# A change to a kernel

A Trainium2 kernel in Tile. Each change is traced through the code before it is run; then its result is given, and at the end why.

## The inputs

From the reference program:

~~~python
kernel_name = 'mk_conv_preact_d2_conv_nchw48_42d280'
~~~

The reference program's inputs, by name, type and shape:

~~~text
x: float32 [1, 48, 256, 256]
L0_conv_w_qkv: float32 [144, 48]
L0_conv_w_dw: float32 [144, 1, 3, 3]
L0_conv_temperature: float32 [8, 1, 1]
L0_conv_w_proj: float32 [48, 48]
L1_conv_Ws: float32 [3, 64, 64]
L1_conv_Hs: float32 [3, 64, 64]
L1_conv_Cs: float32 [3, 48, 48]
~~~

## The kernel

This version passes the check below. Parts that the changes do not touch are left out, as marked.

~~~python
import math
from contextlib import ExitStack
import concourse.bass as bass
import concourse.tile as tile
from concourse import mybir
from concourse._compat import with_exitstack
from concourse.masks import make_identity
F32 = mybir.dt.float32
F32R = mybir.dt.float32r
AF = mybir.ActivationFunctionType
ALU = mybir.AluOpType
AX = mybir.AxisListType
PSUM = bass.MemoryType.PSUM
DRAM = bass.MemoryType.DRAM
C = 48
H = W = 256
HALF = H // 2
P2 = 2 * C
SP3 = 4
PF = 128
KS = 4
KK = KS * KS
NH = 8
HD = C * KK // NH
NT = (H // KS) * (W // KS)
NBORDER = (H // KS + 2) * (W // KS + 2) - NT
EPS = 1e-5
TMAX = 60.0
CH = 7
CR = 9
HC = 3 * C // NH
NP1 = CH * HC
NZ = NP1 // 3
PX = W // KS
H0 = 2
M0 = H0 * HC
M1 = (NH - H0) * HC
GROUPS = [(0, H0), (H0, NH)]
NOT = 2
SR = 4
# ... lines 41 to 46 stand in the diff
    tc: tile.TileContext,
    x: bass.AP,
    w_qkvT: bass.AP,
    w_dw: bass.AP,
    temp: bass.AP,
    w_projT: bass.AP,
# ... lines 53 to 59 left out
):
    nc = tc.nc
    xc = x.rearrange("b c y x -> (b c) y x")
    oc = out.rearrange("b c y x -> (b c) y x")
    const = ctx.enter_context(tc.tile_pool(name="const", bufs=1))
    dram = ctx.enter_context(tc.tile_pool(name="dram", bufs=1, space=DRAM))
# ... lines 66 to 72 stand in the diff
    make_identity(nc, ident)
    plain = const.tile([128, 2], F32, name="plain")
    nc.vector.memset(plain[:, 0:1], 0.0)
    nc.vector.memset(plain[:, 1:2], 1.0)
    ones = const.tile([1, 1], F32, name="ones")
    nc.vector.memset(ones, 1.0)
    tb = const.tile([1, NH], F32, name="tb")
    nc.gpsimd.dma_start(out=tb, in_=temp.rearrange("h a b -> (a b) h"))
    rows_of = [[slice(s * 64 + k, (s + 1) * 64, SP3) for k in range(3)] for s in range(2)]
    plain = const.tile([128, 2], F32, name="plain")
    nc.vector.memset(plain[:, 0:1], 0.0)
    nc.vector.memset(plain[:, 1:2], 1.0)
    gm = const.tile([PF, PF], F32, name="gm")
    wq = const.tile([PF, 64], F32, name="wq")
    nc.vector.memset(wq, 0.0)
# ... lines 88 to 96 stand in the diff
        twice = ini.tile([C, 64 + C], F32, name="twice")
        nc.vector.memset(twice, 0.0)
        w48 = ini.tile([C, 3 * C], F32, name="w48")
        nc.gpsimd.dma_start(out=w48, in_=w_qkvT)
        g48 = ini.tile([C, C], F32, name="g48")
        nc.gpsimd.dma_start(out=g48, in_=gmat[0:C, 0:C])
        p48 = ini.tile([C, C], F32, name="p48")
        nc.gpsimd.dma_start(out=p48, in_=w_projT)
        unit = ident[:C, :C].rearrange("c (i k) -> c i k", k=3)
        for s in range(2):
# ... lines 107 to 109 left out
            nc.vector.tensor_copy(twice[:, s * 64 : s * 64 + C], ident[:C, :C])
        nc.vector.tensor_add(spread, one_half[:, 0], one_half[:, 1])
        def through(lhsT, rhs, more=()):
            ps = ips.tile([128, 512], F32, name="ips")
            ps = ps[: lhsT.shape[1], : rhs.shape[1]]
            pairs = [(lhsT, rhs), *more]
            for i, (a, b) in enumerate(pairs):
                nc.tensor.matmul(ps, lhsT=a, rhs=b, start=(i == 0), stop=(i + 1 == len(pairs)))
            return ps
        def by_head(w, h0, h1):
            return w.rearrange("p (z h e) -> p z h e", z=3, h=NH)[:, :, h0:h1]
        def mixed(w, n):
            return w[:, : n * HC].rearrange("p (h z e) -> p z h e", h=n, z=3)
        ps = through(spread, w48)
        nc.vector.tensor_copy(mixed(wq, H0), by_head(ps, 0, H0))
        ps = through(twice, w48)
        nc.vector.tensor_copy(mixed(wr, NH - H0), by_head(ps, H0, NH))
        nc.vector.tensor_copy(fold, through(one_half[:, 0], twice))
        gs = ini.tile([C, PF], F32, name="gs")
        nc.vector.tensor_copy(gs, through(g48, spread))
        nc.vector.tensor_copy(gm, through(spread, gs))
        wt = ini.tile([C, 2, P2], F32, name="wt")
        nc.vector.memset(wt, 0.0)
        ps = ips.tile([128, 512], F32, name="ips")
        nc.tensor.transpose(ps[:C, :C], p48, ident[:C, :C])
# ... lines 135 to 140 stand in the diff
            src = plain[:, int(value) : int(value) + 1].rearrange("p (u v) -> p u v", u=1)
            eng.copy(t, src.to_broadcast([128, a, b]))
# ... lines 143 to 156 stand in the diff
    rstd0 = const.tile([PF, 1], F32, name="rstd0")
# ... lines 158 to 167 stand in the diff
        pm = pspool.tile([PF, 1], F32, name="pm", tag="pstat")
        nc.tensor.matmul(pm, lhsT=gm, rhs=mv[:, 0:1], start=True, stop=True)
        behind()
        nc.vector.tensor_copy(mean, pm)
        d = pool.tile([PF, 1], F32, name="gsd")
        nc.vector.tensor_sub(d, mv[:, 0:1], mean)
        e = pool.tile([PF, 1], F32, name="gse")
        nc.vector.scalar_tensor_tensor(e, d, d, mv[:, 1:2], ALU.mult, ALU.add)
        pv = pspool.tile([PF, 1], F32, name="pv", tag="pstat")
        nc.tensor.matmul(pv, lhsT=gm, rhs=e, start=True, stop=True)
        behind()
# ... lines 179 to 181 left out
        nc.scalar.activation(g, f, AF.Sqrt)
        nc.vector.reciprocal(rstd, g)
    def both_halves(t, y, n):
        return [t[:, s * HALF + y : s * HALF + y + n, :] for s in range(2)]
    def begin(to, rows, engs, into=True):
        for k in range(3):
            for s in range(2):
                a, b = (to[rows_of[s][k]], rows[s][k::3])
                engs[s % len(engs)].dma_start(out=a if into else b, in_=b if into else a)
    order = [(3, 0), (3, 1), (2, 0), (2, 1), (1, 1), (1, 0), (0, 1), (0, 0)]
    def both_parts(t, k, y, n):
        yw, i = order[k]
        y += yw * WS + i * TP // PX * KS
        return [t[:, y + s * (WS // 2) : y + s * (WS // 2) + n, :] for s in range(2)]
    class Strip:
        def __init__(self, j):
            self.j = j
        def load(self):
            self.xs = cv.tile([64 + C, SR, W], F32, name="xs", bufs=2)
            for s, rows in enumerate(both_halves(xc, SR * self.j, SR)):
                nc.sync.dma_start(out=self.xs[s * 64 : s * 64 + C], in_=rows)
        def run(self, pool):
            self.ot = ots[self.j % len(ots)]
            for i in range(0, SR, 2):
                ps = pool.tile([128, 2, 512], F32, name="big")
                for s in range(2):
                    r = slice(s * 64, s * 64 + C)
                    nc.tensor.matmul(
                        ps[:M1, s, :],
# ... lines 211 to 215 left out
                nc.scalar.activation(
                    self.ot[:, :, i : i + 2, 1 : W + 1],
                    ps[:M1].rearrange("p s (a b) -> p s a b", a=2),
                    AF.Identity,
                    bias=bias[:M1, 1:2],
                )
        def store(self):
# ... lines 223 to 255 stand in the diff
                self.acc,
                self.pad[:, dy : dy + KS, dx : dx + W],
                dwt[:, self.h, tap : tap + 1],
                self.acc,
                ALU.mult,
# ... lines 261 to 267 stand in the diff
            nc.vector.tensor_reduce(self.ss, self.sq.rearrange("p a (x b) -> p x a b", b=KS), AX.XY, ALU.add)
# ... lines 269 to 284 stand in the diff
            z = self.pool.tile([NP1, PX], F32, name="z", bufs=self.bufs)
            nc.vector.tensor_mul(z, y, y)
            nc.vector.tensor_mul(z, z, n)
            nc.vector.scalar_tensor_tensor(z, z, -10.0 / 3.0, z, ALU.add, ALU.mult)
            nc.vector.scalar_tensor_tensor(y, z, 5.0, y, ALU.add, ALU.mult)
            nc.vector.tensor_mul(z, y, y)
            nc.vector.scalar_tensor_tensor(z, z, -0.5 * 0.375**2, n, ALU.mult, ALU.mult)
            nc.vector.scalar_tensor_tensor(y, z, 1.5, y, ALU.add, ALU.mult)
            nc.vector.tensor_scalar(y, y, nmul3[:, self.h : self.h + 1], nadd, ALU.mult, ALU.add)
            self.y = y
        def scale(self):
            acc = self.acc.rearrange("p a (x b) -> p a x b", b=KS)
            y = self.y.rearrange("p (u x v) -> p u x v", u=1, v=1).to_broadcast([NP1, KS, PX, KS])
            nc.vector.tensor_tensor(acc, acc, y, ALU.mult)
        def patches(self):
            self.o = self.pool.tile([NP1, KK, PX], F32, name="o", bufs=self.bufs)
            nc.scalar.copy(
                self.o.rearrange("p (a b) x -> p a b x", a=KS), self.acc.rearrange("p a (x b) -> p a b x", b=KS)
            )
        def high(self):
            self.oh = self.pool.tile([NP1, KK, PX], F32R, name="oh", bufs=self.bufs)
            nc.scalar.copy(self.oh, self.o)
        def low(self, eng=nc.vector):
            self.ol = self.pool.tile([NP1, KK, PX], F32R, name="ol", tag="t4", bufs=self.bufs)
            eng.tensor_sub(self.ol, self.o, self.oh.bitcast(F32))
        def store(self, parts=(0, 1, 2), eng=nc.gpsimd):
            px = slice(self.r * PX, (self.r + 1) * PX)
            for i in parts:
                p = slice(2 * NZ, NP1) if i == 2 else slice(0, 2 * NZ)
                eng.dma_start(
                    out=qkv[self.h][i].rearrange("z j (c k) n -> (z j c) k n", k=KK)[p, :, px],
                    in_=(self.o if i == 2 else (self.ol if i else self.oh).bitcast(F32))[p],
                )
# ... lines 318 to 346 stand in the diff
                nc.tensor.matmul(
                    ps[:, i, :],
                    lhsT=qt[:, r, q0 : q0 + 128],
                    rhs=kts[2 * j + i][:, r // 2, :],
                    start=(r == 0),
                    stop=(r == 2),
                )
    def depthwise_all(h):
        rows = [Depthwise(h, r) for r in range(CR + 1)]
        rows[0].load()
        for i, d in enumerate(rows):
            if i < CR:
                rows[i + 1].load()
            d.first()
            for t in range(1, 9):
# ... lines 362 to 408 stand in the diff
            for y in (0, H + 1):
                nc.gpsimd.dma_start(out=t[:, y, :], in_=zr[: (h1 - h0) * HC])
        xr = xnp.tile([PF, HALF, W], F32, name="xr")
        parts = [8, 24, 32, 32, 16, 8, 4, 4]
        st0 = cst.tile([PF, HALF * W // 512, 6], F32, name="st0")
        for i, LR in enumerate(parts):
            j = sum(parts[:i])
            fill(xr[:, j : j + LR, :], nc.vector if i in (0, 2) else nc.scalar)
            begin(xr[:, j : j + LR, :], both_halves(xc, j, LR), (nc.sync, nc.scalar))
        for j in range(0, HALF, 16):
            for i in range(0, 16, 2):
                nc.vector.bn_stats(st0[:, (j + i) // 2, :], xr[:, j + i : j + i + 2, :].rearrange("p a b -> p (a b)"))
        group_stats(st0, mean0, rstd0, cst, nps)
        for g, w in enumerate((wq, wr)):
            if g:
                both = cst.tile([64 + C, 2], F32, name="both")
                pf = nps.tile([64 + C, 2], F32, name="pf", tag="pstat")
# ... lines 426 to 429 left out
            m = w.shape[1]
            pb = nps.tile([128, 1], F32, name="pb0", tag="pstat")
            if g:
                nc.tensor.matmul(pb[:m], lhsT=w[:C], rhs=both[:C, 0:1], start=True, stop=True)
            for o in (0, 64) if g == 0 else ():
# ... lines 435 to 483 stand in the diff
                        y = c * QR + n * OR + i
                        nc.tensor.matmul(
                            ps[c * 64 : (c + 1) * 64, s, :],
                            lhsT=wq[r],
                            rhs=xr[r, y : y + 2, :].rearrange("p a b -> p (a b)"),
                            start=True,
# ... lines 490 to 496 stand in the diff
            for c in range(2):
# ... lines 498 to 503 stand in the diff
    NX = 3
    one = attention.enter_context(tc.tile_pool(name="one", bufs=2, space=PSUM))
    ots = [cv.tile([M1, 2, SR, W + 2], F32, name=f"ot{i}") for i in range(NOT)]
    def edges():
        for t in ots:
            nc.gpsimd.memset(t[:, :, :, 0:1], 0.0)
            nc.gpsimd.memset(t[:, :, :, W + 1 : W + 2], 0.0)
    with tc.If(nc.values_load(large) > 0):
        edges()
        with tc.tile_pool(name="sps", bufs=2, space=PSUM) as sps:
            for j in range(HALF // SR):
                w = Strip(j)
# ... lines 516 to 522 stand in the diff
        ) as mps:
            for h in range(NH):
                kts = []
                for m in range(NM):
                    kt = mk.tile([128, 2, 512], F32R, name="mkt")
                    load_keys(kt, h, m)
                    kts.append(kt)
                for nb in range(NB):
# ... lines 531 to 534 left out
                    for j in range(4):
                        ps = mps.tile([128, 2, 512], F32, name="mps")
                        logits(ps, qt, kts, nb % 2 * 128, j)
                        cut = mq.tile([128, 1024], F32, name="cut")
                        nc.vector.tensor_scalar(
                            cut, ps.rearrange("p a b -> p (a b)"), 1.0, 0.0, ALU.mult, ALU.max, accum_out=mx[:, j : j + 1]
                        )
# ... lines 542 to 549 stand in the diff
        NK = 4
        NS = 3
        LOADS = (1, 2, 4, 5, 7, 8)
        RP = TP // PX * KS
        NG = NB // G
        keys, queries, values, oaccs = {}, {}, {}, {}
        def load_key(h, m, eng=nc.sync):
            keys[h, m] = ah.tile([128, 2, 512], F32R, name="kt", bufs=14)
            load_keys(keys[h, m], h, m, eng)
        def load_query(h, g):
            queries[h, g] = ah.tile([128, 3, 256], F32R, name="qt", bufs=2)
# ... lines 561 to 567 stand in the diff
            for i in range(4):
                nc.tensor.transpose(ps[:, i, :], values[h, m][:, i * 128 : (i + 1) * 128], ident[:HD, :HD])
            vT = ah.tile([128, 4, HD], F32, name="vT", bufs=8)
            nc.scalar.copy(vT, ps)
            values[h, m] = vT
        border = ao.tile([128, 1], F32, name="border")
        nc.vector.memset(border, math.log(NBORDER))
        def scores(h, *nbs, behind=None):
            blocks = []
            for nb in nbs:
# ... lines 578 to 581 left out
                blocks.append((h, nb, e, zs))
            kts = [keys[h, m] for m in range(NM)]
            for j in range(4):
                for h, nb, e, zs in blocks:
                    b = h * NB + nb
                    ps = big.tile([128, 2, 512], F32, name="big")
                    logits(ps, queries[h, nb // 2], kts, nb % 2 * 128, j)
                    nc.scalar.activation(
                        e[:, j * 1024 : (j + 1) * 1024],
                        ps.rearrange("p a b -> p (a b)"),
# ... lines 592 to 595 left out
                if j == 0 and behind:
                    behind()
            return blocks
        def normalised(h, nb, e, zs):
            zt = asm.tile([128, 1], F32, name="zt")
            nc.vector.tensor_reduce(zt, zs, AX.X, ALU.add)
            rz = asm.tile([128, 1], F32, name="rz")
            nc.vector.reciprocal(rz, zt)
            vn = asm.tile([128, HD], F32, name="vn")
            nc.vector.tensor_scalar_mul(vn, values[h, nb // 4][:, nb % 4, :], rz)
            return e, vn
        def parts_of(slot):
            q, j = divmod(slot, NS)
            return q * (NS + 1) + j, q * (NS + 1) + NS, j
        def weigh(h, g, blocks, pair):
            ps = big.tile([128, 2, 512], F32, name="big")
            for u in range(2):
                m, last, j = parts_of(2 * pair + u)
                for i, (e, vn) in enumerate(blocks):
                    for p in range(NS + 1):
                        c, n = (p, m) if p < NS else (j, last)
                        nc.tensor.matmul(
                            ps[p * 32 : (p + 1) * 32, u, :],
# ... lines 619 to 623 left out
            if g == 0:
                oaccs[h, pair] = ao.tile([128, 2, 512], F32, name="oacc", bufs=4)
                nc.vector.tensor_copy(oaccs[h, pair], ps)
                return
            old = oaccs[h, pair]
            if h == NH - 1 and g == NG - 1 and pair == 2:
                oaccs[h, pair] = pe.tile([128, 2, 512], F32, name="last")
            nc.vector.tensor_add(oaccs[h, pair], ps, old)
        def store(h, pair):
            T = 512 // TP
# ... lines 634 to 639 stand in the diff
                    eng.dma_start(
                        out=rows.rearrange("t c n -> c t n"),
                        in_=oaccs[h, pair][p0:p1, u, :].rearrange("c (t n) -> c t n", t=T),
                    )
        def load_pot0(ki, half, c0, c1, eng):
            w, i = order[0]
            src = os_[(w * 2 + i) * 2 + half].rearrange("(c k) n -> c k n", k=KK)
            r = half * C
            eng.dma_start(out=pot0[ki][r + c0 : r + c1], in_=src[c0:c1, ki * KS : (ki + 1) * KS, :])
# ... lines 649 to 654 left out
        strips = [Strip(j) for j in range(HALF // SR)]
        with tc.manual_schedule():
            load_query(0, 1)
            strips[0].load()
            block, other = scores(0, 0, 1)
            for h in range(NH):
                more = h + 1 < NH
                rows = {r: Depthwise(h + 1, r) for r in range(CR + 1)} if more else {}
                for g in range(NG):
                    p, d, n = rows.get(g - 2), rows.get(g - 1), rows.get(g)
                    if not more and g == 0:
                        convolution.close()
                        early = ExitStack()
                        pe = early.enter_context(tc.tile_pool(name="pe", bufs=1, side="right"))
                        xts = [pe.tile([PF, RP, W], F32, name=f"xt{t}") for t in range(NX)]
                        for t in xts:
                            nc.gpsimd.memset(t, 1.0)
                        pot0 = [ah.tile([128, 2, 512], F32R, name="kt", bufs=14) for _ in range(KS)]
# ... lines 673 to 675 left out
                    if more and CR + 2 <= g < CR + 6:
                        for m in range(2 if g < CR + 5 else 1):
                            load_value(h + 1, (g - CR - 2) * 2 + m)
                    if h > 0 and g == 1:
                        load_value(h, NM - 1)
                    if more and CR + 3 <= g < CR + 6:
                        for m in range(2):
                            load_key(h + 1, (g - CR - 3) * 2 + m)
                    blocks = [normalised(*block)]
                    if h or g:
                        (other,) = scores(h, g * G + 1, behind=p and p.norm)
                    if p:
                        p.root()
# ... lines 689 to 693 left out
                    elif more:
                        load_query(h + 1, g + 2 - NG)
                    if p:
                        p.scale()
                    if d:
                        for t in range(1, 4):
                            d.tap(t)
                    if g + 1 < NG:
                        (block,) = scores(h, (g + 1) * G)
                    elif more:
                        (block,) = scores(h + 1, 0)
                    blocks.append(normalised(*other))
                    if d:
                        for t in range(4, 9):
                            d.tap(t)
# ... lines 709 to 755 left out
        def project(k, pot, part, xt, new):
            R = xt.shape[1]
            PY = R // KS
            xv = xt.rearrange("p (py ki) x -> p ki py x", ki=KS)
            for ki in range(KS):
                ps = new(PY)
# ... lines 762 to 774 left out
        def in_big(n):
            ps = big.tile([128, 2, 512], F32, name="big")
# ... lines 777 to 783 left out
    HW = WS // 2
    PR = 8
    NPC = HW // PR
    CF = 64
    units = [(yw, xh) for yw in range(H // WS) for xh in range(2)]
# ... lines 789 to 791 left out
    def load_piece(yw, i, s, y, n, eng):
        y0 = yw * WS + s * HW + i * PR + y
        for k in range(3):
            eng.dma_start(out=piece(yw, i)[rows_of[s][k], y : y + n, :], in_=x1s[k::3, y0 : y0 + n, :])
    with tc.tile_pool(name="pjx", bufs=1) as pjx, tc.tile_pool(name="pj", bufs=1) as pj, tc.tile_pool(name="pjs", bufs=1) as pjs, tc.tile_pool(
        name="pps", bufs=3, space=PSUM
    ) as pps, tc.tile_pool(name="pp1", bufs=1, space=PSUM) as pp1:
# ... lines 799 to 811 left out
        at = pjs.tile([64, PF], F32, name="at")
# ... lines 813 to 819 left out
        for k, xus_k in enumerate(xus, 1):
            yw, i = order[k]
            ot = pots[k % 3]
# ... lines 823 to 841 left out
        with tc.manual_schedule(engines={mybir.EngineType.PE}):
# ... lines 843 to 856 left out
    with tc.tile_pool(name="lz", bufs=2) as lz, tc.tile_pool(name="lr", bufs=6) as lr, tc.tile_pool(name="ly", bufs=2) as ly, tc.tile_pool(name="ps1", bufs=2, space=PSUM) as ps1, tc.tile_pool(
        name="ps2", bufs=1, space=PSUM
    ) as ps2, tc.tile_pool(name="ps3", bufs=1, space=PSUM) as ps3:
# ... lines 860 to 895 left out
        def over_c(u):
# ... lines 897 to 899 left out
            for p in range(NPC):
                xq = piece(yw, p)
                for g, (y0, n) in enumerate(((0, 3), (3, 3), (6, 2))):
# ... lines 903 to 914 left out
                    to, src = zv[:, :, y : y + n, :], pa[:, :, : n * T3 * C].rearrange("p s (y k) -> p s y k", y=n)
                    copy = nc.scalar.copy if (p * 3 + g) % (4 if u else 2) == 1 else nc.vector.tensor_copy
# ... lines 917 to 953 left out
        def residual(u, q, pc):
# ... lines 955 to 957 left out
            rv = rt[:, :, cols].rearrange("p (s i) x -> p s i x", s=2)
# ... lines 959 to 966 left out
        with tc.manual_schedule():
# ... lines 968 to 973 left out
            late = None
            for u in range(NU):
                yw, xh = units[u]
                ahead = over_c(u + 1) if u + 1 < NU else iter(())
                for q in range(NQ):
# ... lines 979 to 989 left out
                    late = u, q
            over_h(*late)
def kernel(**inputs):
# ... lines 993 to 996 left out
    half = _np.arange(P2) // C
# ... lines 998 to 1017 left out
    for name, a in given:
        a = _np.ascontiguousarray(a)
        arrays[f"in_{name}_dram"] = a
        args.append(nc.dram_tensor(f"in_{name}_dram", a.shape, mybir.dt.from_np(a.dtype), kind="ExternalInput").ap())
    args.append(nc.dram_tensor("out_0_dram", (1, C, H, W), F32, kind="ExternalOutput").ap())
# ... lines 1023 to 1026 left out
~~~

## The check

Each version is built for the chip and then run in the instruction-level simulator with its race detector on. The run must end, and the outputs must be finite and agree with the reference within bounds. A version can fail by a data race, a semaphore race, a deadlock, NaN or inf, wrong values, a read of memory that it has not written, or a refusal by the build. The simulator fills memory that was never written with NaN and refuses most reads of bytes that still belong to an earlier tile. Tile gives a tile its slot at its first write; tiles of one tag take their slots in the order in which the code first writes them, while other ready work may be reordered; a deadlock over slots is found when the kernel is built.

## Change 1, to the kernel above

~~~diff
--- before.py
+++ after.py
@@ -41,6 +41,12 @@
 TP = 256
 T3 = 3
 WS = 64
+HE = HC // 3
+BR = 16
+BQ = 4
+QR = HALF // 2
+BI = (BR + 2) * HE
+BN = 4 * PX
 @with_exitstack
 def conv_preact_kernel(
     ctx: ExitStack,
@@ -66,7 +72,8 @@
     TR = 2 * CR * KS + (CH - 1) * CR * KS
     CN = CR * PX
     t1 = [dram.tile([(h1 - h0) * HC, TR, W + 2], F32, name=f"t1_{h0}") for h0, h1 in GROUPS]
-    qkv = [dram.tile([3, 3, CH, HD, CN + PX], F32, name=f"qkv{h}") for h in range(NH)]
+    qkv = [None] + [dram.tile([3, 3, CH, HD, CN + PX], F32, name=f"qkv{h}") for h in range(1, NH)]
+    qkv0 = dram.tile([3, 3, 4, HD, BQ, BN], F32, name="qkv0")
     os_ = dram.tile([NT // TP, C * KK, TP], F32, name="os_")
     x1s = dram.tile([C, H, W], F32, name="x1s")
     ident = const.tile([128, 128], F32, name="ident")
@@ -88,9 +95,17 @@
     wr = const.tile([64 + C, M1], F32, name="wr")
     wp = const.tile([P2, PF], F32, name="wp")
     spread = const.tile([C, PF], F32, name="spread")
+    same = const.tile([NP1, NP1], F32, name="same")
+    nmul = const.tile([NP1, NH], F32, name="nmul")
+    nadd = const.tile([NP1, 1], F32, name="nadd")
+    nmul3 = const.tile([NP1, NH], F32, name="nmul3")
     taps = ExitStack()
     early_only = taps.enter_context(tc.tile_pool(name="diag", bufs=1))
     fold = early_only.tile([PF, 64 + C], F32, name="fold")
+    band = early_only.tile([BI, 3, 3, HD], F32, name="band")
+    same4 = early_only.tile([HD, HD], F32, name="same4")
+    temp0 = early_only.tile([HD, 1], F32, name="temp0")
+    dws = w_dw.rearrange("(z h e) i a b -> z e h (i a b)", z=3, h=NH)
     with tc.tile_pool(name="ini", bufs=1, side="right") as ini, tc.tile_pool(name="ips", bufs=2, space=PSUM) as ips:
         one_half = ini.tile([C, 2, PF], F32, name="half")
         nc.vector.memset(one_half, 0.0)
@@ -135,6 +150,75 @@
         for s in range(2):
             nc.vector.tensor_copy(wt[:, s, s * C : (s + 1) * C], ps[:C, :C])
         nc.vector.tensor_copy(wp, through(wt[:, 0], one_half[:, 0], [(wt[:, 1], one_half[:, 1])]))
+        w27 = ini.tile([HE, 3, 9], F32, name="w27")
+        for z in range(3):
+            nc.gpsimd.dma_start(out=w27[:, z, :], in_=dws[z][:, 0, :])
+        pick6 = ini.tile([HE, BR + 2, HE], F32, name="pick6")
+        nc.vector.tensor_copy(
+            pick6, ident[:HE, :HE].rearrange("k (u c) -> k u c", u=1).to_broadcast([HE, BR + 2, HE])
+        )
+        dwk = ini.tile([BI, 3, 3, 3], F32, name="dwk")
+        nc.vector.tensor_copy(
+            dwk.rearrange("p z a b -> p (z a b)"),
+            through(pick6.rearrange("k y c -> k (y c)"), w27.rearrange("c z t -> c (z t)")),
+        )
+        moved = ini.tile([BI, 3, HD], F32, name="moved")
+        for dy in range(3):
+            nc.vector.tensor_copy(
+                moved[:, dy, :].rearrange("p (l c k) -> p l c k", l=4, c=HE),
+                ident[:BI, dy * HE : dy * HE + HD].rearrange("p (l k c) -> p l c k", l=4, c=HE),
+            )
+        for z in range(3):
+            for dx in range(3):
+                to = band[:, z, dx, :]
+                for dy in range(3):
+                    at = moved[:, dy, :]
+                    if dy == 0:
+                        nc.vector.tensor_scalar_mul(to, at, dwk[:, z, dy, dx : dx + 1])
+                    else:
+                        nc.vector.scalar_tensor_tensor(to, at, dwk[:, z, dy, dx : dx + 1], to, ALU.mult, ALU.add)
+        pick4 = ini.tile([4, 4, HD // 4], F32, name="pick4")
+        nc.vector.tensor_copy(
+            pick4, ident[:4, :4].rearrange("k (l u) -> k l u", u=1).to_broadcast([4, 4, HD // 4])
+        )
+        pick4 = pick4.rearrange("k l u -> k (l u)")
+        nc.vector.tensor_copy(same4, through(pick4, pick4))
+        tabs = const.tile([1, 2], F32, name="tabs")
+        nc.vector.tensor_reduce(tabs[:, 0:1], tb, AX.X, ALU.max)
+        nc.vector.tensor_reduce(tabs[:, 1:2], tb, AX.X, ALU.min, negate=True)
+        tlarge = const.tile([1, 1], F32, name="tlarge")
+        nc.vector.tensor_reduce(tlarge, tabs, AX.X, ALU.max)
+        large = const.tile([1, 1], mybir.dt.int32, name="large")
+        nc.vector.tensor_single_scalar(large, tlarge, TMAX, ALU.is_gt)
+        pick = ini.tile([2 * CH, NP1], F32, name="pick")
+        nc.vector.memset(pick, 0.0)
+        nc.vector.tensor_copy(
+            pick.rearrange("k (z j c) -> k z j c", j=CH, z=3)[:, 0:2],
+            ident[: 2 * CH, : 2 * CH]
+            .rearrange("k (z j u) -> k z j u", j=CH, u=1)
+            .to_broadcast([2 * CH, 2, CH, 6]),
+        )
+        pk = ips.tile([128, 512], F32, name="ips")[:NP1, :NP1]
+        nc.tensor.matmul(pk, lhsT=pick, rhs=pick, start=True, stop=True)
+        nc.vector.tensor_copy(same, pk)
+        row = ini.tile([1, NH + 1, NP1], F32, name="row")
+        rv = row.rearrange("u i (z j c) -> u i z j c", j=CH, z=3)
+        nc.vector.memset(row, 0.0)
+        for i in range(NH):
+            nc.vector.tensor_copy(
+                rv[:, i, 0], tb[:, i : i + 1].rearrange("u (j c) -> u j c", j=1).to_broadcast([1, CH, 6])
+            )
+        nc.vector.memset(rv[:, :NH, 1], 1.0)
+        nc.vector.memset(rv[:, NH, 2], 1.0)
+        pr = ips.tile([128, 512], F32, name="ips")[:NP1, : NH + 1]
+        for i in range(NH + 1):
+            nc.tensor.matmul(pr[:, i : i + 1], lhsT=row[:, i, :], rhs=ones, start=True, stop=True)
+        nc.vector.tensor_copy(nmul, pr[:, :NH])
+        nc.vector.tensor_copy(nadd, pr[:, NH : NH + 1])
+        nc.vector.tensor_scalar_mul(nmul3, nmul, 0.375)
+        one4 = ini.tile([1, HD], F32, name="one4")
+        nc.vector.memset(one4, 1.0)
+        nc.vector.tensor_copy(temp0, through(one4, tb[:, 0:1]))
     def fill(t, eng, value=0.0):
         if eng is nc.scalar:
             _, a, b = t.shape
@@ -143,14 +227,10 @@
         else:
             eng.memset(t, value)
     dwt = const.tile([NP1, NH, 9], F32, name="dwt")
-    dws = w_dw.rearrange("(z h e) i a b -> z e h (i a b)", z=3, h=NH)
     for z in range(3):
         for j in range(CH):
             p = (z * CH + j) * 6
             nc.gpsimd.dma_start(out=dwt[p : p + 6], in_=dws[z])
-    diag = early_only.tile([NP1, 9, NP1], F32, name="diag")
-    for t in range(9):
-        nc.gpsimd.tensor_scalar_mul(diag[:, t, :], ident[:NP1, :NP1], dwt[:, 0, t : t + 1])
     nmx = const.tile([128, NH * NT // 128], F32, name="nmx")
     nc.vector.memset(nmx, 0.0)
     mean0 = const.tile([PF, 1], F32, name="mean0")
@@ -158,10 +238,6 @@
     mean1 = const.tile([PF, 1], F32, name="mean1")
     rstd1 = const.tile([PF, 1], F32, name="rstd1")
     bias = const.tile([128, 2], F32, name="bias")
-    same = const.tile([NP1, NP1], F32, name="same")
-    nmul = const.tile([NP1, NH], F32, name="nmul")
-    nadd = const.tile([NP1, 1], F32, name="nadd")
-    nmul3 = const.tile([NP1, NH], F32, name="nmul3")
     def group_stats(st, mean, rstd, pool, pspool, behind=lambda: None):
         mv = pool.tile([PF, 2], F32, name="mv")
         nc.vector.bn_aggr(mv, st.rearrange("p n s -> p (n s)"))
@@ -223,33 +299,20 @@
             for s, rows in enumerate(both_halves(t1[1][:, 1:, :], SR * self.j, SR)):
                 nc.sync.dma_start(out=rows, in_=self.ot[:, s])
     class Depthwise:
-        def __init__(self, h, r, pool=None):
+        def __init__(self, h, r):
             self.h, self.r = h, r
-            self.pool, self.bufs = (pool, 4) if pool else (cv, 1)
-        def load(self, engs=(nc.sync,)):
+            self.pool, self.bufs = cv, 1
+        def load(self):
             g = [i for i, (h0, h1) in enumerate(GROUPS) if h0 <= self.h < h1][0]
             c0 = (self.h - GROUPS[g][0]) * HC
             self.pad = self.pool.tile([NP1, KS + 2, W + 2], F32, name="pad", bufs=2 * self.bufs)
             rows = t1[g][c0 : c0 + HC, self.r * KS : self.r * KS + CH * CR * KS, :]
             rows = rows.rearrange("(z c) (j y) x -> z j c y x", z=3, j=CH)[:, :, :, : KS + 2, :]
             for z in range(3):
-                engs[z % len(engs)].dma_start(out=self.pad[z * NZ : (z + 1) * NZ], in_=rows[z])
+                nc.sync.dma_start(out=self.pad[z * NZ : (z + 1) * NZ], in_=rows[z])
         def first(self):
             self.acc = self.pool.tile([NP1, KS, W], F32, name="acc", bufs=2)
             nc.scalar.mul(self.acc, self.pad[:, 0:KS, 0:W], dwt[:, self.h, 0:1])
-        def taps_on_tensor(self, diag, ps):
-            for i in range(2):
-                for tap in range(9):
-                    dy, dx = divmod(tap, 3)
-                    y = dy + 2 * i
-                    nc.tensor.matmul(
-                        ps[:, i, :],
-                        lhsT=diag[:, tap, :],
-                        rhs=self.pad[:, y : y + 2, dx : dx + W],
-                        start=(tap == 0),
-                        stop=(tap == 8),
-                    )
-            self.acc = ps.rearrange("p i (a x) -> p (i a) x", a=2)
         def tap(self, tap):
             dy, dx = divmod(tap, 3)
             nc.vector.scalar_tensor_tensor(
@@ -261,7 +324,7 @@
                 ALU.add,
             )
         def square(self):
-            self.sq = self.pool.tile([NP1, KS, W], F32, name="sq", tag="t4" if self.bufs == 1 else "sq", bufs=self.bufs)
+            self.sq = self.pool.tile([NP1, KS, W], F32, name="sq", tag="t4", bufs=self.bufs)
             nc.scalar.activation(self.sq, self.acc, AF.Square)
         def reduce(self):
             self.ss = self.pool.tile([NP1, PX], F32, name="ss", bufs=self.bufs)
@@ -269,16 +332,10 @@
         def norm(self):
             self.pn = one.tile([NP1, PX], F32, name="pn", tag="one")
             nc.tensor.matmul(self.pn, lhsT=same, rhs=self.ss, start=True, stop=True)
-        def root(self, on_scalar=False):
+        def root(self):
             n = self.pool.tile([NP1, PX], F32, name="n", bufs=2)
             nc.vector.tensor_scalar_max(n, self.pn, 1e-24)
             y = self.pool.tile([NP1, PX], F32, name="y", bufs=2)
-            if on_scalar:
-                nc.scalar.activation(n, n, AF.Sqrt)
-                nc.vector.reciprocal(y, n)
-                nc.vector.tensor_scalar(y, y, nmul[:, self.h : self.h + 1], nadd, ALU.mult, ALU.add)
-                self.y = y
-                return
             nc.vector.tensor_scalar(
                 y.bitcast(mybir.dt.int32), n.bitcast(mybir.dt.int32), -0.5, 1597463007.0, ALU.mult, ALU.add
             )
@@ -318,29 +375,33 @@
     NB = NT // 128
     G = 2
     NM = NT // 512
-    def load(to, src, n0, n1, eng=nc.sync):
+    def load(to, h, i, z, n0, n1, eng=nc.sync, r0=0, r1=HD):
+        if h == 0:
+            b, n = divmod(n0, KS * BN)
+            src = qkv0[i, z].rearrange("l r b n -> b r l n")[b, r0:r1, n // BN : (n + n1 - n0) // BN, :]
+            eng.dma_start(out=to.rearrange("p (l n) -> p l n", n=BN), in_=src)
+            return
+        src = qkv[h][i, z]
         n = n0
         while n < n1:
             j = min(n // CN, CH - 1)
             m = min(n1, (j + 1) * CN if j < CH - 1 else NT)
-            eng.dma_start(out=to[:, n - n0 : m - n0], in_=src[j, :, n - j * CN : m - j * CN])
+            eng.dma_start(out=to[:, n - n0 : m - n0], in_=src[j, r0:r1, n - j * CN : m - j * CN])
             n = m
     def load_keys(kt, h, m, eng=nc.sync):
         col = m * 512, (m + 1) * 512
-        k0, k1 = (qkv[h][i, 1] for i in range(2))
         to = kt.bitcast(F32)
-        load(to[0:HD, 0, :], k0, *col, eng)
-        load(to[HD:128, 0, :], k1[:, 0:32], *col, eng)
-        load(to[0:64, 1, :], k1[:, 32:], *col, eng)
-        load(to[64:128, 1, :], k1[:, 32:], *col, eng)
+        load(to[0:HD, 0, :], h, 0, 1, *col, eng)
+        load(to[HD:128, 0, :], h, 1, 1, *col, eng, 0, 32)
+        load(to[0:64, 1, :], h, 1, 1, *col, eng, 32)
+        load(to[64:128, 1, :], h, 1, 1, *col, eng, 32)
     def load_queries(qt, h, g):
         col = g * 256, (g + 1) * 256
         to = qt.bitcast(F32)
         for i in range(2):
-            qi = qkv[h][i, 0]
-            load(to[0:HD, i, :], qi, *col)
-            load(to[HD:128, i, :], qi[:, 0:32], *col)
-            load(to[i * 64 : (i + 1) * 64, 2, :], qi[:, 32:], *col)
+            load(to[0:HD, i, :], h, i, 0, *col)
+            load(to[HD:128, i, :], h, i, 0, *col, nc.sync, 0, 32)
+            load(to[i * 64 : (i + 1) * 64, 2, :], h, i, 0, *col, nc.sync, 32)
     def logits(ps, qt, kts, q0, j):
         for i in range(2):
             for r in range(3):
@@ -362,47 +423,72 @@
                 d.tap(t)
             for f in (d.square, d.reduce, d.norm, d.root, d.scale, d.patches, d.high, d.low, d.store):
                 f()
-    def depthwise_first():
-        with tc.tile_pool(name="dg", bufs=1) as dg, tc.tile_pool(name="dps", bufs=3, space=PSUM) as dps:
-            rows = [Depthwise(0, r, dg) for r in range(CR + 1)]
-            on_tensor = [r for r in range(CR + 1) if r % 2 == 0 or r == CR]
-            def on_row(r):
-                if r in on_tensor:
-                    rows[r].taps_on_tensor(diag, dps.tile([NP1, 2, 512], F32, name="dps"))
-                else:
-                    rows[r].first()
-                    for t in range(1, 9):
-                        rows[r].tap(t)
-            for d in rows[:2]:
-                d.load((nc.sync, nc.scalar))
-            for d in rows[2:6]:
-                d.load()
-            with tc.manual_schedule(engines={mybir.EngineType.PE}):
-                on_row(0)
-                for i in range(0, CR + 1, 2):
-                    if i + 1 not in on_tensor:
-                        on_row(i + 1)
-                    on_row(min(i + 2, CR))
-                    for d in rows[i + 6 : i + 8]:
-                        d.load()
-                    for d in rows[i : i + 2]:
-                        late = d.r >= CR - 1
-                        d.square()
-                        d.reduce()
-                        d.norm()
-                        d.root(on_scalar=True)
-                        d.scale()
-                        d.patches()
-                        d.high()
-                        d.store((0,), nc.sync)
-                        d.low(nc.vector if late else nc.gpsimd)
-                        d.store((1,), nc.sync if late else nc.gpsimd)
-                        d.store((2,), nc.gpsimd if late else nc.sync)
+    class Banded:
+        def __init__(self, b, z, pad, spare):
+            self.b, self.z, self.pad, self.spare = b, z, pad, spare
+        def load(self):
+            rows = t1[0][self.z * HE : (self.z + 1) * HE]
+            for q in range(4):
+                y = q * QR + self.b * BR
+                nc.sync.dma_start(
+                    out=self.pad[0 : BR * HE, q, :], in_=rows[:, y : y + BR, :].rearrange("c y x -> y c x")
+                )
+            for y in range(BR, BR + 2):
+                y0 = self.b * BR + y
+                nc.sync.dma_start(out=self.pad[y * HE : (y + 1) * HE], in_=rows[:, y0 : y0 + 3 * QR + 1 : QR, :])
+        def taps(self, pool, half):
+            if half == 0:
+                self.ps = pool.tile([HD, 2, 512], F32, name="bps")
+            to = self.ps[:, half, :].rearrange("p (q k x) -> p q x k", q=2, k=KS)
+            for dx in range(3):
+                nc.tensor.matmul(
+                    to,
+                    lhsT=band[:, self.z, dx, :],
+                    rhs=self.pad[:, half * 2 : half * 2 + 2, dx : dx + W].rearrange("p q (x k) -> p q x k", k=KS),
+                    start=(dx == 0),
+                    stop=(dx == 2),
+                )
+            self.acc = self.ps.rearrange("p i (q k x) -> p (i q) k x", q=2, k=KS)
+        def square(self):
+            self.sq = self.spare["sq"]
+            nc.scalar.activation(
+                self.sq.rearrange("p q n -> p (q n)"), self.ps.rearrange("p i n -> p (i n)"), AF.Square
+            )
+        def reduce(self):
+            self.ss = small.tile([HD, 4, PX], F32, name="ss4")
+            nc.vector.tensor_reduce(self.ss, self.sq.rearrange("p q (k x) -> p q x k", k=KS), AX.X, ALU.add)
+        def norm(self, pool):
+            self.pn = pool.tile([HD, BN], F32, name="pn4")
+            nc.tensor.matmul(self.pn, lhsT=same4, rhs=self.ss.rearrange("p q x -> p (q x)"), start=True, stop=True)
+        def root(self):
+            n = small.tile([HD, BN], F32, name="n4")
+            nc.vector.tensor_scalar_max(n, self.pn, 1e-24)
+            nc.scalar.activation(n, n, AF.Sqrt)
+            self.y = small.tile([HD, BN], F32, name="y4")
+            nc.vector.reciprocal(self.y, n)
+            if self.z == 0:
+                nc.vector.tensor_scalar_mul(self.y, self.y, temp0)
+        def scale(self):
+            self.o = self.spare["o"]
+            y = self.y.rearrange("p (q u x) -> p q u x", q=4, u=1).to_broadcast([HD, 4, KS, PX])
+            nc.vector.tensor_tensor(self.o.rearrange("p k (q x) -> p q k x", q=4), self.acc, y, ALU.mult)
+        def copy(self):
+            self.o = self.spare["o"]
+            nc.scalar.copy(self.o.rearrange("p k (q x) -> p q k x", q=4), self.acc)
+        def high(self):
+            self.oh = self.spare["oh"].bitcast(F32R)
+            nc.scalar.copy(self.oh, self.o)
+        def low(self):
+            self.ol = self.spare["ol"].bitcast(F32R)
+            nc.vector.tensor_sub(self.ol, self.o, self.oh.bitcast(F32))
+        def store(self, i, eng):
+            o = (self.o if i == 2 else (self.ol if i else self.oh).bitcast(F32))
+            eng.dma_start(out=qkv0[i, self.z].rearrange("l (a k) b n -> b (l a) k n", k=KS)[self.b], in_=o)
     with tc.tile_pool(name="xn", bufs=1) as xnp, tc.tile_pool(name="cst", bufs=1) as cst, tc.tile_pool(
         name="oip", bufs=1
-    ) as oip, tc.tile_pool(
-        name="nps", bufs=2, space=PSUM
-    ) as nps, tc.tile_pool(name="pw", bufs=3, space=PSUM) as pw:
+    ) as oip, tc.tile_pool(name="small", bufs=2) as small, tc.tile_pool(
+        name="nps", bufs=1, space=PSUM
+    ) as nps, tc.tile_pool(name="pw", bufs=1, space=PSUM) as pw, tc.tile_pool(name="pu", bufs=2, space=PSUM) as pu:
         zr = cst.tile([128, W + 2], F32, name="zr")
         nc.gpsimd.memset(zr, 0.0)
         for (h0, h1), t in zip(GROUPS, t1):
@@ -435,49 +521,19 @@
                 nc.tensor.matmul(pb[o : o + m], lhsT=w[:64], rhs=mean0[:64], start=True, stop=True)
             m = 128 if g == 0 else m
             nc.vector.tensor_scalar_mul(bias[:m, g : g + 1], pb[:m], -1.0)
-        tabs = const.tile([1, 2], F32, name="tabs")
-        nc.vector.tensor_reduce(tabs[:, 0:1], tb, AX.X, ALU.max)
-        nc.vector.tensor_reduce(tabs[:, 1:2], tb, AX.X, ALU.min, negate=True)
-        tlarge = const.tile([1, 1], F32, name="tlarge")
-        nc.vector.tensor_reduce(tlarge, tabs, AX.X, ALU.max)
-        large = const.tile([1, 1], mybir.dt.int32, name="large")
-        nc.vector.tensor_single_scalar(large, tlarge, TMAX, ALU.is_gt)
-        pick = cst.tile([2 * CH, NP1], F32, name="pick")
-        nc.vector.memset(pick, 0.0)
-        nc.vector.tensor_copy(
-            pick.rearrange("k (z j c) -> k z j c", j=CH, z=3)[:, 0:2],
-            ident[: 2 * CH, : 2 * CH]
-            .rearrange("k (z j u) -> k z j u", j=CH, u=1)
-            .to_broadcast([2 * CH, 2, CH, 6]),
-        )
-        pk = nps.tile([NP1, NP1], F32, name="pk", tag="pstat")
-        nc.tensor.matmul(pk, lhsT=pick, rhs=pick, start=True, stop=True)
-        nc.vector.tensor_copy(same, pk)
-        row = cst.tile([1, NH + 1, NP1], F32, name="row")
-        rv = row.rearrange("u i (z j c) -> u i z j c", j=CH, z=3)
-        nc.vector.memset(row, 0.0)
-        for i in range(NH):
-            nc.vector.tensor_copy(
-                rv[:, i, 0], tb[:, i : i + 1].rearrange("u (j c) -> u j c", j=1).to_broadcast([1, CH, 6])
-            )
-        nc.vector.memset(rv[:, :NH, 1], 1.0)
-        nc.vector.memset(rv[:, NH, 2], 1.0)
-        pr = nps.tile([NP1, NH + 1], F32, name="pr", tag="pstat")
-        for i in range(NH + 1):
-            nc.tensor.matmul(pr[:, i : i + 1], lhsT=row[:, i, :], rhs=ones, start=True, stop=True)
-        nc.vector.tensor_copy(nmul, pr[:, :NH])
-        nc.vector.tensor_copy(nadd, pr[:, NH : NH + 1])
-        nc.vector.tensor_scalar_mul(nmul3, nmul, 0.375)
         OR = 4
-        QR = HALF // 2
-        ois = [oip.tile([128, 2, OR, W + 2], F32, name=f"oi{i}") for i in range(5)]
+        NQ1 = QR // OR
+        ois = [oip.tile([128, 2, OR, W + 2], F32, name=f"oi{i}") for i in range(4)]
         for t in ois:
             nc.gpsimd.memset(t[:, :, :, 0:1], 0.0)
             nc.gpsimd.memset(t[:, :, :, W + 1 : W + 2], 0.0)
-        for n in range(QR // OR):
-            ot = ois[n % len(ois)]
+        done = []
+        def mix(n):
+            ot = ois[len(done) % len(ois)]
+            first = len(done) < AHEAD
             for i in range(0, OR, 2):
-                ps = pw.tile([128, 2, 512], F32, name="pw")
+                of = pu if first and (len(done) * 2 + i // 2) % 3 else pw
+                ps = of.tile([128, 2, 512], F32, name="pw", tag="bps" if of is pu else "pw")
                 for c in range(2):
                     for s in range(2):
                         r = slice(s * 64, (s + 1) * 64)
@@ -490,7 +546,7 @@
                             stop=True,
                         )
                 dst, src = ot[:, :, i : i + 2, 1 : W + 1], ps.rearrange("p s (a b) -> p s a b", a=2)
-                if i:
+                if i and first:
                     nc.vector.tensor_scalar_add(dst, src, bias[:, 0:1])
                 else:
                     nc.scalar.activation(dst, src, AF.Identity, bias=bias[:, 0:1])
@@ -498,6 +554,55 @@
                 to = t1[0][:, 1 : H + 1, :].rearrange("c (s y) x -> c s y x", s=2)
                 to = to[:, :, c * QR + n * OR : c * QR + (n + 1) * OR, :]
                 (nc.gpsimd if c else nc.sync).dma_start(out=to, in_=ot[c * 64 : c * 64 + M0])
+            done.append(n)
+        def spare(p, y, n=4):
+            return xr[:p, y : y + n, :].rearrange("p a b -> p (a b)")
+        AHEAD = 8
+        pads = [spare(BI, y, 5)[:, : 4 * (W + 2)].rearrange("p (q x) -> p q x", q=4) for y in (60, 65, 70, 75)]
+        spares = [
+            {k: spare(HD, y).rearrange("p (q n) -> p q n", q=4) for k, y in ys.items()}
+            for ys in (dict(sq=8, o=0, oh=16, ol=124), dict(sq=12, o=4, oh=80, ol=20))
+        ]
+        units = []
+        for b in range(BQ):
+            for z in (1, 0, 2):
+                units.append(Banded(b, z, pads[len(units) % len(pads)], spares[len(units) % 2]))
+        behind = {0: [7, 8], 1: [9, 10], 2: [11], 3: [12], 4: [13], 5: [14]}
+        LEAD = 3
+        with tc.manual_schedule():
+            for n in [NQ1 - 1, *range(AHEAD - 1)]:
+                mix(n)
+                if n == 5:
+                    for u in units[:LEAD]:
+                        u.load()
+            for k, u in enumerate([*units, None]):
+                before = units[k - 1] if k else None
+                scaled = before and before.z < 2
+                if u:
+                    u.taps(pu, 0)
+                if scaled:
+                    before.norm(nps)
+                    before.root()
+                    before.scale()
+                for n in behind.get(k, ()):
+                    mix(n)
+                if scaled:
+                    before.high()
+                    before.store(0, nc.scalar)
+                if u:
+                    u.taps(pu, 1)
+                    if k + LEAD < len(units):
+                        units[k + LEAD].load()
+                if scaled:
+                    before.low()
+                    before.store(1, nc.gpsimd)
+                if u and u.z < 2:
+                    u.square()
+                    u.reduce()
+                elif u:
+                    u.copy()
+                    u.store(2, nc.scalar)
+    taps.close()
     attention = ExitStack()
     convolution = ExitStack()
     cv = convolution.enter_context(tc.tile_pool(name="cv", bufs=1, side="right"))
@@ -516,7 +621,7 @@
                 w.load()
                 w.run(sps)
                 w.store()
-        for h in range(NH):
+        for h in range(1, NH):
             depthwise_all(h)
         with tc.tile_pool(name="mk", bufs=NM) as mk, tc.tile_pool(name="mq", bufs=2) as mq, tc.tile_pool(
             name="mps", bufs=2, space=PSUM
@@ -542,8 +647,6 @@
                     b = h * NB + nb
                     nc.vector.tensor_reduce(nmx[:, b : b + 1], mx, AX.X, ALU.max, negate=True)
     edges()
-    depthwise_first()
-    taps.close()
     with tc.tile_pool(name="ahead", bufs=2) as ah, tc.tile_pool(name="ae", bufs=3) as ae, tc.tile_pool(
         name="asm", bufs=6
     ) as asm, tc.tile_pool(name="ao", bufs=1) as ao, tc.tile_pool(name="big", bufs=3, space=PSUM) as big:
@@ -561,7 +664,7 @@
             load_queries(queries[h, g], h, g)
         def load_value(h, m):
             vt = ah.tile([HD, 4 * 128], F32, name="vt")
-            load(vt, qkv[h][2, 2], m * 512, (m + 1) * 512)
+            load(vt, h, 2, 2, m * 512, (m + 1) * 512)
             values[h, m] = vt
         def turn(h, m):
             ps = one.tile([128, 4, HD], F32, name="pst", tag="one")
@@ -634,6 +737,15 @@
             for u in range(2):
                 m, last, j = parts_of(2 * pair + u)
                 for p0, p1, n, c in ((0, HD, m, 0), (HD, 128, last, j * 32)):
+                    if h == 0:
+                        b, l = n // 2, n % 2 * 2
+                        rows = os_.rearrange("(q w) r (l x) -> w r l q x", w=4, x=PX)[b % 2 * 2 + b // 2]
+                        for v in range(2):
+                            nc.gpsimd.dma_start(
+                                out=rows[c : c + p1 - p0, l + v],
+                                in_=oaccs[h, pair][p0:p1, u, v * BN : (v + 1) * BN].rearrange("c (q x) -> c q x", q=4),
+                            )
+                        continue
                     rows = os_.rearrange("(w t v) c n -> w v t c n", v=2, t=T)[n // 2, n % 2]
                     rows = rows[:, h * HD + c : h * HD + c + p1 - p0, :]
                     eng = (nc.sync, nc.scalar, nc.gpsimd)[(2 * pair + u) % 3] if h == NH - 1 else nc.gpsimd
~~~

### Trace

1. The diff in order.
   - Constants: HE=6, BR=16, BQ=4, QR=64, BI=108, BN=256.
   - DRAM: `qkv[0]` becomes None; `qkv0` is [3,3,4,96,4,256].
   - Pool `diag`: holds `band`, `same4`, `temp0` in place of `diag`.
   - Setup in `ini`/`ips`: builds the band matrices, `same`, `nmul*`, `large`.
   - `Depthwise`: loses its first-head variants.
   - `load`: gets a head-0 layout.
   - `Banded`: replaces `depthwise_first` and uses slices of `xr` as scratch.
   - PSUM pools: nps 1, pw 1, pu 2. `oip` goes from 5 tiles to 4.
   - `mix(n)`: replaces the loop, under a manual schedule.
   - `taps.close()`: moves earlier. `depthwise_all` starts at head 1.
   - `store`: gets a head-0 branch.

2. Is the band matrix right? `pick6` column y*6+c selects channel c, so `through(pick6, w27)` puts the weights at partition y*6+c as (z a b), [108,27]. `moved[:, dy]` takes identity column dy*6+(l*4+k)*6+c, which is input row l*4+k+dy, channel c, and sets it at output l*24+c*4+k. The last column is 12+95=107, inside BI. The first dy writes `to` and the others add. `band[:, z, dx]` is [108,96] and fully written before use.

3. Does the pad match that partition order? `load` puts y=0..15, channels inner, on partitions 0..95 for each quarter q, and rows 16 and 17 on 96..107. For b=3, y=17: y0=65, rows 65,129,193,257, all below TR=288. Rows 0 and 257 come from the `zr` DMAs. All 108 x 1032 words are written. For rows 0..15 the DRAM side has one dim more than the SBUF side; the retained `Depthwise.load` pairs [42,6,258] with [7,6,6,258] in the same form, and the partition walk stays one dim on the SBUF side.

4. Are the t1 rows written when loaded? `mix(n)` writes image rows 4n..4n+3 of each of four quarters. Band 0 needs rows -1..16, thus n=15 and 0..4; the loads come after n=5. Band 1 (rows 15..32) needs n=3..8: unit 3 loads at k=0 after 7 and 8. Band 2 (31..48) needs up to n=12: unit 6 loads at k=3, after 12. Band 3 (47..64) needs n=11..15 and n=0: unit 9 loads at k=6, after 14 at k=5. Tile tracks the DRAM tile, so each load waits for those writes.

5. Does scratch in `xr` destroy rows still wanted? Mix n reads rows 4n..4n+3 and 64+4n..64+4n+3. The pads cover 60..79: n=15 and 0..3. Spare 0 covers 0..3, 8..11, 16..19, 124..127: n=0, 2, 4, 15. Spare 1 covers 4..7, 12..15, 20..23, 80..83: n=1, 3, 5, 4. All are issued before the first band load; later mixes read 24..59 and 88..123. These are disjoint. All views are of the one tile, so its tracked accesses order them.

6. Are pads and spares reused too soon? Step k loads unit k+3 into pad (k+3)%4, that of unit k-1, whose taps precede. Spares alternate; unit k+2 writes into the spare of unit k, and each write follows the earlier accesses to its own bytes, store DMAs included where they read them, through tracked dependencies. For example unit 2 (z=2) copies into `o` of spare 0 at k=2, after unit 0's high, low and stores at k=1.

7. PSUM: does it fit, and can the slots deadlock? A [.,2,512] F32 tile is two banks. `pu` has tag `bps` for both kinds of tile: 4 banks. `pw`: 2. `nps`: tag pstat 1 and pn4 1. The total is 8. In `group_stats`, `pm` is copied to `mean` before `pv` is written, so one pstat slot serves. Whatever lies in the unshown lines between `pf` and `pb` cannot be checked. After eight mixes only `pw` is used by mix. Unit k needs the slot of k-2, last read by `scale` at step k-1 or by `copy` at k-2, both earlier in program order. PE waits for `ss` from the previous step, so no cycle appears. At k=12, `before` is z=2 and nothing runs.

8. Do the taps accumulate correctly? Each half is its own bank, with start at dx=0 and stop at dx=2. By the Trainium skill's PSUM page, a first matmul clears the whole bank on its quadrants; no other group shares that bank, so half 1 leaves half 0 alone. Output strides (256,1,64) give memory order q,k,x. Square keeps that order; the reduce over k gives [96,4,64]; `same4` sums the 24 partitions of one l, giving 6 channels x 16 taps, the head's 96 values. Then max, Sqrt, reciprocal, and `temp0` only for z=0, as in the removed `nmul` path.

9. Are the operands legal? `scale` has one PSUM input (`acc`) and one SBUF input (`y`), within the VectorE rule of at most one tensor from PSUM. Two-SBUF-input operations start at partition 0. GpSimd only issues DMAs and SBUF memsets here, so PSUM is not touched by it. The F32R views are of written F32 bytes.

10. Does the store agree with `load`? Partition l*24+c*4+ki with k=kj goes to row (c*4+ki)*4+kj; l stride 98304 equals 24 x 4096, so (l a) merges. `Depthwise.store` for other heads uses c*16+ki*4+kj, the same order. Keys m=3: n0=1536, b=1, n=512, l slice 2..4, [.,2,256], matching `to`. A 256-wide query takes one l. Row ranges 0:32 and 32:96 fit 32 and 64 partitions.

11. Head 0 orders positions as b,l,q,x. Is it undone? Keys, queries and values use the same order, so only output columns matter. Patch row q*16+b*4+l lies in chunk q*4+b at column l*64+x. The ordinary store puts chunk w*4+v*2+t at w*4+t*2+v. The head-0 branch selects q*4+(b%2)*2+b//2 and column row l+v. For n=7: b=3, l=2, index 3, l rows 2 and 3. These agree, with the channel base at h*96=0.

12. Names and space. `same`, `nmul3`, `large` are built in `ini` from `tb`, loaded earlier. `small` is bound before `Banded` runs. All printed head-0 reads pass through `load`. SBUF: `oip` drops 8256 bytes and `cst` about 5 KB, while `small` adds 6144, so that phase shrinks. `fold`, `band`, `temp0` have no printed use after `taps.close()`.

13. No fault stands. The riskiest new access is scratch inside `xr` while mixes still read it; the row ranges of step 5 and `[NQ1 - 1, *range(AHEAD - 1)]` close it. The remaining risk is in left-out lines and in how the builder balances the new DMA shapes. The forecast is that the check is passed.

Verdict before the run: it passes the check (chance of passing: 83 in 100).

### Result

The version passed the check.

## Why change 1 passed

A near version produced NaN or inf:

~~~text
NonfiniteError: t1_0_60 has 6192 nan elements, 100%
~~~

From that version to this one:

~~~diff
--- before.py
+++ after.py
@@ -568,5 +568,5 @@
             for z in (1, 0, 2):
                 units.append(Banded(b, z, pads[len(units) % len(pads)], spares[len(units) % 2]))
-        behind = {0: [7], 1: [8], 2: [9, 10], 3: [11], 4: [12], 5: [13], 6: [14]}
+        behind = {0: [7, 8], 1: [9, 10], 2: [11], 3: [12], 4: [13], 5: [14]}
         LEAD = 3
         with tc.manual_schedule():
~~~

The easiest place to break is the order in which `mix` fills `t1[0]` and `Banded` reads it back. A read traced ahead of its write gets no wait from Tile, since no earlier write exists to depend on; the simulator then delivers the NaN of unwritten DRAM.

Unit 3 is the first of band 1. It is loaded at k=0, because `units[k + LEAD].load()` has LEAD 3. Its last DMA, y=17, takes `y0 = self.b * BR + y` = 33 and reads rows 33, 97, 161 and 225. A row of `t1` holds the image row before it, so these are image row 32 of each quarter, which `mix(8)` writes. `0: [7, 8]` puts that mix ahead of the load.

The near version had `0: [7], 1: [8]`, so row 33 was unwritten at the load. That DMA moves 6 channels x 4 quarters x 258 columns = 6192 elements, the message's count and its 100%. The y=16 DMA, image row 31, was already filled by `mix(7)`. The array fits `t1_0`; the message does not print the instruction, so the unit is likely rather than named.

The near table also had `mix(12)` at k=4, after unit 6's load at k=3; the passing one has `3: [12]`. That second late write was not reached (not run).

The trace in hindsight. Step 4 decided it: band 1 needs n=3..8 with 7 and 8 ahead of the load at k=0, and band 2 needs 12 ahead of the load at k=3. Those are the two places where the near table was late. Step 13 put the greatest risk in the `xr` scratch instead; that concern closed too.

Step 12 is false where it says "`same`, `nmul3`, `large` are built in `ini` from `tb`": `same` comes from `pick`, a copy of `ident`; only the other two come from `tb`.

Step 7 left the lines between `pf` and `pb` open, and step 13 the builder's balancing of the new DMA shapes. The pass settles both for the build and simulator; a chip run was not run.

To carry over. When a hand-ordered schedule reads a DRAM buffer in bands with halo rows, find for each band the producer of its last halo row and check that it is issued before that band's first load.
